# A change to a kernel

A Trainium2 kernel in Tile for eight cores. Each change is traced through the code before it is run; then its result is given, and at the end why.

## The inputs

From the reference program:

~~~python
kernel_name = 'mk_seq_postln_d1_jaxref_r2_9bd3cb'
~~~

The reference program's inputs, by name, type and shape, before any split over the cores:

~~~text
L0_attn_x: bfloat16 [4, 2048, 512]
L0_attn_band_importance: bfloat16 [1, 1024]
L0_attn_Wq: bfloat16 [512, 512]
L0_attn_bq: bfloat16 [512]
L0_attn_Wk: bfloat16 [512, 512]
L0_attn_bk: bfloat16 [512]
L0_attn_Wv: bfloat16 [512, 512]
L0_attn_bv: bfloat16 [512]
L0_attn_Wo: bfloat16 [512, 512]
L0_attn_bo: bfloat16 [512]
L0_attn_gamma: bfloat16 [512]
L0_attn_beta: bfloat16 [512]
L0_ffn_weight: bfloat16 [512, 512]
~~~

## The kernel

This version passes the check below.

~~~python
import numpy as np
from contextlib import ExitStack
from concourse import mybir
import concourse.bass as bass
BF = mybir.dt.bfloat16
F16 = mybir.dt.float16
I32 = mybir.dt.int32
F32 = mybir.dt.float32
ACT = mybir.ActivationFunctionType
OP = mybir.AluOpType
AX = mybir.AxisListType
ET = mybir.EngineType
D = 512
L = 2048
LB = 1024
HG = 4
KT = 16
QBS = [(0, 256), (256, 256), (512, 256), (768, 128), (896, 128)]
SCALE = 1.0 / float(np.sqrt(32.0))
EPS = 1e-5
LANES = 2
SAFE = 60.0
RND = 192.0
RS = 1.0 / float(np.sqrt(512.0))
def input_shard_spec():
    return {"L0_attn_x": (("core_a", "core_b"), None, None)}
def _hadamard():
    h = np.array([[1.0]])
    while h.shape[0] < D:
        h = np.block([[h, h], [h, -h]])
    return h
class Jobs:
    STEP = 1810
    def __init__(self):
        self.items = []
        self.now = 0
        self.cur = 0
        self.done = set()
        self.dve = 0
        self.bank = 0
        self.spent = 0
        self.acc = 0
        self.holder = None
        self.pool = 0
    def add(self, name, gen, lane=None, cost=525, after=0, deps=()):
        self.items.append([name, gen, after, lane, cost, deps])
    def _step(self, item):
        if self.holder and item[4]:
            item = self.holder
        try:
            pe, evac, rest, item[4], *later = next(item[1])
        except StopIteration:
            self.done.add(item[0]); print("JOB", item[0], self.now/1000)
            self.items.remove(item)
            return
        self.spent += pe
        self.cur += pe
        if evac is None:
            self.holder = item
            item[2] = self.cur
            return
        self.holder = None if pe else self.holder
        self.dve = max(self.dve, self.cur + 100) + evac
        if pe:
            self.bank = self.dve + 150
        self.dve += rest
        item[2] = self.dve + 150 + sum(later)
    def begin(self, taken):
        self.now += self.STEP
        self.cur = self.now + taken
    def fill(self, limit, wait, cap):
        end = self.now + limit
        while True:
            lanes, pick, at = set(), None, end
            for it in self.items:
                if it[3] is not None and it[3] in lanes or not self.done.issuperset(it[5]):
                    continue
                lanes.add(it[3])
                if not it[4]:
                    if it[2] <= end and self.dve - self.cur <= cap:
                        pick, at = it, self.cur
                        break
                    continue
                if self.holder not in (None, it):
                    continue
                t = max(self.cur, it[2], self.bank)
                if t + it[4] <= end and t < at and t <= self.cur + wait and self.dve - t - it[4] <= cap + 300:
                    pick, at = it, t
            if pick is None:
                break
            self.cur = at
            self._step(pick)
    def need(self, name):
        while name not in self.done:
            self._step(next(it for it in self.items if it[0] == name))
    def flush(self):
        while self.items:
            self._step(self.items[0])
def kernel(tc, ins, outs):
    nc = tc.nc
    x = ins["L0_attn_x"]
    out = outs[0][:, :, :].flatten_outer_dims().rearrange("(r i p) d -> i p r d", r=8, p=128)
    ident_d = nc.inline_tensor(np.eye(128).astype(mybir.dt.np(BF)), name="ident_c")
    had_d = nc.inline_tensor(_hadamard().astype(mybir.dt.np(F16)), name="hada_c")
    with ExitStack() as st:
        E = st.enter_context
        cst = E(tc.sbuf_pool(name="cst", bufs=1))
        pp = E(tc.sbuf_pool(name="pp", bufs=12))
        wk = E(tc.sbuf_pool(name="wk", bufs=1))
        sm = E(tc.sbuf_pool(name="sm", bufs=4))
        gt = E(tc.sbuf_pool(name="gt", bufs=2))
        S_ps = E(tc.psum_pool(name="S_ps", bufs=3))
        A_ps = E(tc.psum_pool(name="A_ps", bufs=1))
        X_ps = E(tc.psum_pool(name="X_ps", bufs=1))
        manual = tc.manual_schedule(engines={ET.PE, ET.Activation, ET.DVE, ET.Pool, ET.SP})
        manual.__enter__()
        V, A, G, T = nc.vector, nc.scalar, nc.gpsimd, nc.tensor
        ident = cst.tile([128, 128], BF, name="ident")
        xr = cst.tile([128, 8, D], BF, name="xr")
        wf = cst.tile([128, 4, D], BF, name="wf")
        mwork = gt.tile([128, 8, D], BF, name="every")
        bcol = cst.tile([128, 3, 4], BF, name="bcol")
        wT = {n: cst.tile([128, 4, D], BF, name="wT_" + n) for n in "kqvof"}
        xT = cst.tile([128, 4, L], BF, name="xT")
        wkey = {"k": "L0_attn_Wk", "q": "L0_attn_Wq", "v": "L0_attn_Wv", "o": "L0_attn_Wo"}
        half = nc.sync.partition_id() % 2
        start = [half * 1024, 1024 - half * 1024]
        def load_wT(n, a, b):
            nc.sync.dma_start_transpose(out=wT[n][:, :, a:b], in_=ins[wkey[n]][a:b, :])
        def load_xT(a, b):
            o, r = a // 1024, a % 1024
            nc.sync.dma_start_transpose(out=xT[:, :, a:b], in_=x[0, bass.ds(start[o] + r, b - a), :])
        nc.scalar.dma_start(out=ident[:], in_=ident_d[:, :])
        wkq = gt.tile([128, 8, D], BF, name="every")
        for i, n in enumerate("kqv"):
            nc.scalar.dma_start(out=wkq[:, i, :], in_=ins[wkey[n]][0:128, :])
        work = mwork[0:1, 0:3, :].rearrange("p a d -> p (a d)")
        nc.gpsimd.dma_start(out=work[:, 0:LB], in_=ins["L0_attn_band_importance"][:, :])
        for i, nm in enumerate(("L0_attn_bk", "L0_attn_bq", "L0_attn_bv")):
            nc.gpsimd.dma_start(out=bcol[:, i, :], in_=ins[nm][:].rearrange("(c p) -> p c", p=128))
        ident16 = cst.tile([128, 128], F16, name="ident16")
        load_xT(0, 256)
        load_xT(256, 512)
        load_xT(512, 1024)
        load_xT(1024, 1536)
        load_xT(1536, 2048)
        for n in "kqv":
            load_wT(n, 128, 512)
        load_wT("o", 0, 512)
        nc.sync.dma_start(out=wf[:], in_=ins["L0_ffn_weight"][:, :].rearrange("(c p) d -> p c d", p=128))
        nc.sync.dma_start(out=xr[:], in_=x[0, bass.ds(start[0], 1024), :].rearrange("(t p) d -> p t d", p=128))
        hada_t = cst.tile([128, 4, D], F16, name="hada_t")
        nc.sync.dma_start(out=hada_t[:], in_=had_d[:, :].rearrange("(c p) d -> p c d", p=128))
        bc = cst.tile([128, 3, D], BF, name="bc")
        gamma, beta, bo_b = bc[:, 0, :], bc[:, 1, :], bc[:, 2, :]
        for i, nm in enumerate(("L0_attn_gamma", "L0_attn_beta", "L0_attn_bo")):
            nc.sync.dma_start(out=bc[:, i, :], in_=ins[nm][:].rearrange("(a d) -> a d", a=1).broadcast_to([128, D]))
        kT = cst.tile([128, HG, L], BF, name="kT")
        qT = cst.tile([128, HG, 1024], BF, name="qT")
        v = cst.tile([128, KT, 16, 33], BF, name="v")
        mcol = cst.tile([128, KT], F32, name="mcol")
        one = cst.tile([1, 1], BF, name="one")
        G.memset(one[:], 1.0)
        epst = cst.tile([128, 1], F32, name="epst")
        G.memset(epst[:], EPS)
        neghalf = cst.tile([128, 2], F32, name="neghalf")
        G.memset(neghalf[:], -0.5)
        G.tensor_copy(ident16[:], ident[:])
        bqk = cst.tile([128, 2, 4], F32, name="bqk")
        wide = [False]
        def side(dt):
            if wide[0]:
                t = S_ps.tile([128, 1024], F32, name="S")
                f = t[:, 0:512]
            else:
                t = X_ps.tile([128, 512], F32, name="side")
                f = t[:, :]
            return f if dt == F32 else f.bitcast(dt)
        def f_tr(oc):
            def g():
                ps = side(BF)
                for c in range(4):
                    T.transpose(ps[:, c * 128:(c + 1) * 128], wf[:, oc, c * 128:(c + 1) * 128], ident[:])
                V.tensor_copy(wT["f"][:, :, oc * 128:(oc + 1) * 128], ps[:, 0:512].rearrange("p (c k) -> p c k", c=4))
                yield 280, 330, 0, 0
            return g()
        def proj_job(n, hg, a, b, act=False):
            dst, bi = (kT, 0) if n == "k" else (qT, 1)
            def g():
                ps = side(F32)[:, 0:b - a]
                for c in range(4):
                    T.matmul(ps, lhsT=wT[n][:, c, hg * 128:(hg + 1) * 128], rhs=xT[:, c, a:b], start=c == 0, stop=c == 3)
                    if c == 1 and b - a == 512:
                        yield 525, None, 0, 525
                if act:
                    A.activation(dst[:, hg, a:b], ps, ACT.Identity, bias=bqk[:, bi, hg:hg + 1])
                else:
                    V.tensor_scalar(dst[:, hg, a:b], ps, bqk[:, bi, hg:hg + 1], None, op0=OP.add)
                yield b - a, 600, 0, 0
            return g()
        def v_job(hg, k4):
            def g():
                ps = side(F32)
                for i in range(4):
                    kt = k4 * 4 + i
                    for c in range(4):
                        T.matmul(ps[:, i * 128:(i + 1) * 128], lhsT=xT[:, c, kt * 128:(kt + 1) * 128], rhs=wT["v"][:, c, hg * 128:(hg + 1) * 128], start=c == 0, stop=c == 3)
                    if i == 1:
                        yield 550, None, 0, 550
                V.tensor_tensor(v[:, k4 * 4:(k4 + 1) * 4, hg * 4:(hg + 1) * 4, 0:32], ps.rearrange("p (i h d) -> p i h d", i=4, h=4),
                                mcol[:, k4 * 4:(k4 + 1) * 4].unsqueeze(2).unsqueeze(3).broadcast_to([128, 4, 4, 32]), op=OP.mult)
                yield 550, 600, 0, 0
            return g()
        keep = mwork[0:1, 5:7, :].rearrange("p a d -> p (a d)")
        def mask_top():
            top = cst.tile([1, 8], BF, name="top8")
            G.memset(work[:, LB:LB + 8], 3.0e38)
            V.max(out=top[:], in_=work[:, 0:LB])
            V.memset(top[:, 3:8], 3.0e38)
            V.match_replace(out=work[:, 0:LB + 8], in_to_replace=top[:], in_values=work[:, 0:LB + 8], imm_value=-3.3e38)
            V.tensor_scalar(keep, work[:, 0:LB], -3.2e38, None, op0=OP.is_gt)
        def mask_job():
            ps = side(F32)
            for kt in range(8):
                T.matmul(ps[:, kt:kt + 1], lhsT=keep[:, kt * 128:(kt + 1) * 128], rhs=one[:], start=True, stop=True)
            mnat = cst.tile([128, 24], F32, name="mnat")
            V.memset(mnat[:], 1.0)
            V.tensor_copy(mnat[:, 0:8], ps[:, 0:8])
            V.tensor_copy(mnat[:, 16:24], ps[:, 0:8])
            hv = V.partition_id() % 2
            V.tensor_copy(mcol[:], mnat[:, bass.ds(hv * 8, 16)])
            G.tensor_copy(v[:, :, :, 32], mcol[:].unsqueeze(2).broadcast_to([128, KT, 16]))
            yield 560, 600, 300, 0
        top2 = cst.tile([128, 2, 4], F32, name="top2")
        ones4 = cst.tile([128, 4], BF, name="ones4")
        G.memset(ones4[:], 0.0)
        for h in range(4):
            G.memset(ones4[32 * h:32 * h + 32, h:h + 1], 1.0)
        def bound_job(hg):
            sq = [wk.tile([128, 1024], BF, name="sq%d" % i) for i in range(3)]
            for i in range(3):
                src = qT[:, hg, :] if i == 2 else kT[:, hg, i * 1024:(i + 1) * 1024]
                G.tensor_tensor(sq[i][:], src, src, op=OP.mult)
            J.pool = max(J.pool, J.dve) + 6300
            yield 0, 0, 0, 700, J.pool - J.dve + 400
            ps = side(F32)
            for i in range(24):
                T.matmul(ps[:, i * 4:(i + 1) * 4], lhsT=sq[i // 8][:, (i % 8) * 128:(i % 8 + 1) * 128], rhs=ones4[:], start=True, stop=True)
            V.tensor_reduce(top2[:, 0, hg:hg + 1], ps[:, 0:64], axis=AX.X, op=OP.max)
            V.tensor_reduce(top2[:, 1, hg:hg + 1], ps[:, 64:96], axis=AX.X, op=OP.max)
            yield 700, 500, 0, 0
        flag = cst.tile([1, 1], I32, name="flag")
        def flag_job():
            mine = cst.tile([128, 2], F32, name="mine")
            V.tensor_reduce(mine[:], top2[:], axis=AX.X, op=OP.max)
            every = cst.tile([128, 8, 2], F32, name="tops")
            with tc.collective(replica_groups=[list(range(8))], shared_outs=[every[:]], sems=1) as cc:
                (recv,) = cc.sems
                cc.remote_dma_broadcast_einops(every[:], mine[:], remote_sem=recv, repeat="R p f -> S p R f")
                cc.wait_inc(recv, 16, acquire=[every[:]])
            yield 0, 0, 200, 0, 15000
            m2 = cst.tile([128, 2], BF, name="m2")
            with nc.allow_low_precision("a bound with a wide margin"):
                V.tensor_reduce(m2[:], every[:].rearrange("p r f -> p f r"), axis=AX.X, op=OP.max)
            yield 0, 0, 200, 200
            ps = side(F32)
            for i in range(2):
                T.matmul(ps[0:1, i * 128:(i + 1) * 128], lhsT=m2[:, i:i + 1], rhs=ident[:], start=True, stop=True)
            t2 = cst.tile([1, 4], F32, name="t2")
            V.tensor_reduce(t2[:, 0:2], ps[0:1, 0:256].rearrange("p (i k) -> p i k", i=2), axis=AX.X, op=OP.max)
            V.tensor_tensor(t2[:, 2:3], t2[:, 0:1], t2[:, 1:2], op=OP.mult)
            V.tensor_scalar(t2[:, 3:4], t2[:, 2:3], (SAFE / SCALE) ** 2, None, op0=OP.is_le)
            V.tensor_scalar(flag[:], t2[:, 3:4], -1.0, 1.0, op0=OP.mult, op1=OP.add)
            yield 200, 400, 500, 0
        J = Jobs()
        wide[0] = True
        junk = cst.tile([128, 512], BF, name="junk")
        V.memset(junk[:], 0.0)
        jexp = sm.tile([128, 1], F32, name="jexp")
        A.preload_act_table_set("natural_log_exp_and_others")
        A.activation(jexp[:], junk[:, 0:1], ACT.Exp)
        acc = [A_ps.tile([128, 512], F32, name="acc")]
        def warm(n):
            for _ in range(n):
                T.matmul(acc[0][:, 264:512], lhsT=ident[:], rhs=junk[:, 0:248], start=True, stop=True, skip_group_check=True)
        def w_first(i, n):
            ps = side(BF)
            for c in range(4):
                T.transpose(ps[:, c * 128:(c + 1) * 128], wkq[:, i, c * 128:(c + 1) * 128], ident[:])
            A.copy(wT[n][:, :, 0:128], ps[:, 0:512].rearrange("p (c k) -> p c k", c=4))
        for _ in range(5):
            T.matmul(acc[0][:], lhsT=junk[:, 0:128], rhs=junk[:], start=True, stop=True)
        w_first(0, "k")
        w_first(1, "q")
        warm(4)
        G.tensor_copy(bqk[:], bcol[:, 0:2, :])
        mask_top()
        for g in (proj_job("k", 0, 0, 256, True), proj_job("q", 0, 0, 256, True)):
            for _ in g:
                pass
        w_first(2, "v")
        warm(2)
        J.add("k0a", proj_job("k", 0, 256, 512))
        J.done.add("k00")
        J.add("mask", mask_job())
        J.add("v00", v_job(0, 0))
        J.add("k01", proj_job("k", 0, 512, 1024))
        J.add("v01", v_job(0, 1))
        J.add("k02", proj_job("k", 0, 1024, 1536))
        J.add("v02", v_job(0, 2))
        J.add("k03", proj_job("k", 0, 1536, 2048))
        J.add("v03", v_job(0, 3))
        J.add("q0b", proj_job("q", 0, 256, 512))
        J.add("q0c", proj_job("q", 0, 512, 1024))
        J.add("b0", bound_job(0), lane="b", cost=0, deps=["k0%d" % i for i in range(4)] + ["q0b", "q0c"])
        cb = cst.tile([128, D], F32, name="cb")
        def o_job():
            bvr = wk.tile([128, 4, 128], BF, name="bvr", tag="tr0")
            G.tensor_copy(bvr[:], bcol[:, 2, :].unsqueeze(2).broadcast_to([128, 4, 128]))
            J.pool = max(J.pool, J.dve) + 700
            yield 0, 0, 0, 1050, J.pool - J.dve + 400
            ps = side(F32)
            for c in range(4):
                T.matmul(ps, lhsT=bvr[:, c, :], rhs=wT["o"][:, c, :], start=c == 0, stop=c == 3)
            V.tensor_tensor(cb[:], ps, bo_b, op=OP.add)
            yield 1050, 600, 0, 0
        def f_job():
            for oc in range(4):
                wq = wf
                s = sm.tile([128, 4], F32, name="fs")
                V.tensor_reduce(s[:, 0:1], wq[:, oc, :], axis=AX.X, op=OP.add, apply_absolute_value=True)
                V.tensor_scalar(s[:, 1:2], s[:, 0:1], 1.0 / D, 1e-5, op0=OP.mult, op1=OP.max)
                V.tensor_scalar(s[:, 2:3], s[:, 1:2], 0.5, None, op0=OP.mult)
                V.tensor_scalar(s[:, 3:4], s[:, 1:2], -0.5, None, op0=OP.mult)
                a = wk.tile([128, D], BF, name="qq0")
                b = wk.tile([128, D], BF, name="qq1")
                V.tensor_scalar(a[:], wq[:, oc, :], s[:, 2:3], s[:, 1:2], op0=OP.is_gt, op1=OP.mult)
                V.tensor_scalar(b[:], wq[:, oc, :], s[:, 3:4], s[:, 1:2], op0=OP.is_lt, op1=OP.mult)
                V.tensor_tensor(wq[:, oc, :], a[:], b[:], op=OP.subtract)
                yield 0, 0, 2400, 280
                yield from f_tr(oc)
        for hg in range(1, 4):
            J.add("k%d0" % hg, proj_job("k", hg, 0, 512))
            J.add("q%da" % hg, proj_job("q", hg, 0, 512))
            J.add("v%d0" % hg, v_job(hg, 0))
            for i in range(1, 4):
                J.add("k%d%d" % (hg, i), proj_job("k", hg, i * 512, (i + 1) * 512))
                J.add("v%d%d" % (hg, i), v_job(hg, i))
            J.add("q%dc" % hg, proj_job("q", hg, 512, 1024))
            J.add("b%d" % hg, bound_job(hg), lane="b", cost=0, deps=["k%d%d" % (hg, i) for i in range(4)] + ["q%da" % hg, "q%dc" % hg])
            if hg == 2:
                J.add("o", o_job(), cost=0, after=45000)
                J.add("f", f_job(), cost=0, after=45000)
        ctx = {}
        tail = [False]
        def rstd(mv, n):
            r = sm.tile([128, 2], F32, name="rstd")
            if tail[0]:
                A.activation(r[:, 0:n], mv[:, 0:n, 1], ACT.Ln, bias=epst[:])
                A.activation(r[:, 0:n], r[:, 0:n], ACT.Exp, scale=-0.5)
            else:
                G.tensor_scalar(r[:, 0:n], mv[:, 0:n, 1], EPS, None, op0=OP.add)
                G.tensor_tensor(r[:, 0:n], r[:, 0:n], neghalf[:], op=OP.pow) if n == 2 else G.tensor_tensor(r[:, 0:1], r[:, 0:1], neghalf[:, 0:1], op=OP.pow)
            return [r[:, k:k + 1] for k in range(n)]
        def after_rstd():
            J.pool = max(J.pool, J.dve + 100) + 1000
            return J.pool - J.dve + 100
        def stats(src, mv):
            s6 = sm.tile([128, 6], F32, name="s6")
            V.bn_stats(out=s6[:], in_=src)
            V.bn_aggr(out=mv, in_=s6[:])
        def send(t, o):
            every = gt.tile([128, 8, D], BF, name="every")
            with tc.collective(replica_groups=[list(range(8))], shared_outs=[every[:]], sems=1) as cc:
                (recv,) = cc.sems
                cc.remote_dma_broadcast_einops(every[:], o, remote_sem=recv, repeat="R p f -> S p R f")
                cc.wait_inc(recv, 16, acquire=[every[:]])
            nc.sync.dma_start(out=out[t], in_=every[:])
        def send_halves(t, o):
            ev = [gt.tile([128, 8, D], BF, name="every")[:, 0:4, :].rearrange("p a (b d) -> p (a b) d", b=2) for _ in range(2)]
            with tc.collective(replica_groups=[list(range(8))], shared_outs=ev, sems=2) as cc:
                for h in range(2):
                    cc.remote_dma_broadcast_einops(ev[h], o[:, h * 256:(h + 1) * 256], remote_sem=cc.sems[h], repeat="R p f -> S p R f")
                for h in range(2):
                    cc.wait_inc(cc.sems[h], 16, acquire=[ev[h]])
            for h in range(2):
                nc.sync.dma_start(out=out[t][:, :, h * 256:(h + 1) * 256], in_=ev[h])
        def post_job(t0, n, cx, xrow, emit, ahead=None):
            def w(shape, dt, nm, tag=None):
                tag = tag or nm
                return [wk.tile(shape, dt, name=nm + str((t0 + k) % 4), tag=tag + str((t0 + k) % 4)) for k in range(n)]
            def moments(nm):
                return sm.tile([128, 2, 2], F32, name=nm)
            K = range(n)
            xa = w([128, D], F32, "xa")
            y, z = w([128, D], F32, "y"), w([128, D], F32, "z")
            for k in K:
                G.tensor_tensor(xa[k][:], xrow(k), cb[:], op=OP.add)
            mv1, mv2, mv3 = moments("mv1"), moments("mv2"), moments("mv3")
            cT = w([128, 4, 128], BF, "cT", "tr")
            def turn(k, c0, c1):
                ps = side(BF)
                for c in range(c0, c1):
                    T.transpose(ps[:, c * 128:(c + 1) * 128], cx[:, k, c * 128:(c + 1) * 128], ident[:])
                V.tensor_copy(cT[k][:, c0:c1, :], ps[:, c0 * 128:c1 * 128].rearrange("p (c k) -> p c k", c=c1 - c0))
            def times_wo(k, ps, c):
                T.matmul(ps, lhsT=cT[k][:, c, :], rhs=wT["o"][:, c, :], start=c == 0, stop=c == 3)
            if ahead:
                turn(0, 0, 3)
                yield 0, 0, 0, 0
                ps = side(F32)
                for c in range(2):
                    times_wo(0, ps, c)
                yield 0, 0, 0, 0
                times_wo(0, ps, 2)
                turn(0, 3, 4)
                warm(2)
            else:
                for k in K:
                    turn(k, 0, 4)
                    yield 280, 330, 0, 280 if k < n - 1 else 525
            for k in K:
                if not ahead:
                    ps = side(F32)
                    for c in range(3):
                        times_wo(k, ps, c)
                        if c == 1:
                            yield 525, None, 0, 525
                times_wo(k, ps, 3)
                if ahead:
                    warm(ahead[0])
                V.tensor_tensor(y[k][:], ps, xa[k][:], op=OP.add)
                G.tensor_tensor(xa[k][:], xrow(k), beta, op=OP.add)
                stats(y[k][:], mv1[:, k, :])
                yield 525, 650, 950, 525 if k < n - 1 else 0
            r1 = rstd(mv1, n)
            yield 0, 0, 0, 0, after_rstd()
            for k in K:
                V.scalar_tensor_tensor(y[k][:], y[k][:], mv1[:, k, 0:1], gamma, op0=OP.subtract, op1=OP.mult)
                V.scalar_tensor_tensor(z[k][:], y[k][:], r1[k], xa[k][:], op0=OP.mult, op1=OP.add)
                stats(z[k][:], mv2[:, k, :])
                yield 0, 0, 2400, 0
            r2 = rstd(mv2, n)
            yield 0, 0, 0, 0, after_rstd()
            x1 = w([128, D], F16, "x1")
            for k in K:
                V.tensor_scalar(x1[k][:], z[k][:], mv2[:, k, 0:1], r2[k], op0=OP.subtract, op1=OP.mult)
            yield 0, 0, 470 * n, 280
            zT = w([128, 4, 128], F16, "zT", "tr")
            for k in K:
                ps = side(F16)
                for c in range(4):
                    T.transpose(ps[:, c * 128:(c + 1) * 128], x1[k][:, c * 128:(c + 1) * 128], ident16[:])
                V.tensor_copy(zT[k][:], ps[:, 0:512].rearrange("p (c k) -> p c k", c=4))
                yield 280, 330, 0, 280 if k < n - 1 else 525
            f = [sm.tile([128, 4], F32, name="f4") for _ in K]
            qq = w([128, D], BF, "qq")
            for k in K:
                ps = side(F32)
                for c in range(4):
                    T.matmul(ps, lhsT=zT[k][:, c, :], rhs=hada_t[:, c, :], start=c == 0, stop=c == 3)
                    if c == 1:
                        yield 525, None, 0, 525
                if ahead:
                    warm(ahead[1])
                V.tensor_reduce(f[k][:, 0:1], ps, axis=AX.X, op=OP.max, apply_absolute_value=True)
                V.tensor_scalar(f[k][:, 1:2], f[k][:, 0:1], 1.0 / 7.0, 1e-5 / (7.0 * RS), op0=OP.mult, op1=OP.max)
                V.reciprocal(f[k][:, 2:3], f[k][:, 1:2])
                V.tensor_scalar(qq[k][:], ps, f[k][:, 2:3], RND, op0=OP.mult, op1=OP.add)
                V.tensor_scalar(f[k][:, 3:4], f[k][:, 1:2], RS, None, op0=OP.mult)
                yield 525, 2050, 70, 525 if k < n - 1 else 280
            qTt = w([128, 4, 128], BF, "qTt", "tr")
            for k in K:
                ps = side(BF)
                for c in range(4):
                    T.transpose(ps[:, c * 128:(c + 1) * 128], qq[k][:, c * 128:(c + 1) * 128], ident[:])
                V.tensor_scalar(qTt[k][:], ps[:, 0:512].rearrange("p (c k) -> p c k", c=4), RND, 7.0, op0=OP.subtract, op1=OP.min)
                yield 280, 450, 0, 280 if k < n - 1 else 525
            for k in K:
                ps = side(F32)
                for c in range(4):
                    T.matmul(ps, lhsT=qTt[k][:, c, :], rhs=wT["f"][:, c, :], start=c == 0, stop=c == 3)
                    if c == 1:
                        yield 525, None, 0, 525
                V.scalar_tensor_tensor(y[k][:], ps, f[k][:, 3:4], x1[k][:], op0=OP.mult, op1=OP.add)
                stats(y[k][:], mv3[:, k, :])
                yield 525, 650, 950, 525 if k < n - 1 else 0
            r3 = rstd(mv3, n)
            yield 0, 0, 0, 0, after_rstd()
            o = w([128, D], BF, "o", "qq")
            for k in K:
                for part in (slice(0, 256), slice(256, 512)) if ahead else (slice(0, 512),):
                    V.tensor_scalar(o[k][:, part], y[k][:, part], mv3[:, k, 0:1], r3[k], op0=OP.subtract, op1=OP.mult)
            J.pool = max(J.pool, J.dve) + 4000 * n
            yield 0, 0, 470 * n, 0
            for k in K:
                emit(k, o[k][:])
            yield 0, 0, 0, 0
        J.add("flag", flag_job(), lane="flag", cost=0, deps=["b0", "b1", "b2", "b3"])
        order = [(0, 0), (0, 1), (0, 2), (1, 0), (1, 1), (2, 0), (3, 0), (2, 1), (3, 1), (1, 2), (2, 2), (3, 2)] + [(hg, qb) for qb in (3, 4) for hg in range(4)]
        steps = []
        for hg, qb in order:
            nk = 512 // QBS[qb][1]
            for k0 in range(0, KT, nk):
                steps.append((hg, qb, k0, nk))
        P = {}
        def qk(s):
            hg, qb, k0, nk = steps[s]
            q0, qn = QBS[qb]
            if hg == 0 and qb == 0 and k0 < 4:
                if k0 == 2:
                    J.need("k0a")
            else:
                J.need("k%d%d" % (hg, (k0 + nk - 1) // 4))
            if (hg, qb) != (0, 0):
                J.need("q%d%s" % (hg, ("b" if hg == 0 else "a") if q0 + qn <= 512 else "c"))
            Sx = [S_ps.tile([128, 1024], F32, name="S") for _ in range(2)]
            for k in range(nk):
                kt = k0 + k
                for h in range(4):
                    T.matmul(Sx[h // 2][:, (h % 2) * 512 + k * qn:(h % 2) * 512 + (k + 1) * qn], lhsT=kT[32 * h:32 * h + 32, hg, kt * 128:(kt + 1) * 128],
                             rhs=qT[32 * h:32 * h + 32, hg, q0:q0 + qn], start=True, stop=True, tile_position=(32 * h, 0))
            for hh in range(2):
                p = pp.tile([128, 1024], BF, name="p")
                A.activation(p[:], Sx[hh][:], ACT.Exp, scale=SCALE)
                P[s, hh] = p
        def av(s):
            hg, qb, k0, nk = steps[s]
            q0, qn = QBS[qb]
            if k0 == 0 and s:
                acc[0] = A_ps.tile([128, 512], F32, name="acc")
            nq = qn // 128
            a = acc[0][:, 0:nq * 132].rearrange("p (t h d) -> p t h d", t=nq, h=4)
            J.need("v%d%d" % (hg, k0 // 4))
            for k, h in [(k, hh + h) for hh in (0, 2) for k in range(nk) for h in range(2)] if s == N - 1 else [(k, h) for k in range(nk) for h in range(4)]:
                kt = k0 + k
                for t in range(nq):
                    o = (h % 2) * 512 + k * qn + t * 128
                    T.matmul(a[:, t, h, :], lhsT=P[s, h // 2][:, o:o + 128], rhs=v[:, kt, hg * 4 + h, :],
                             start=kt == 0 and t == 0 and h == 0, stop=kt == KT - 1, skip_group_check=True)
            if k0 + nk == KT:
                if hg == 0:
                    ctx[qb] = wk.tile([128, nq, D], BF, name="ctx%d" % qb)
                rc = sm.tile([128, 2, 4], F32, name="rc")
                V.reciprocal(rc[:, 0:nq, :], a[:, :, :, 32])
                V.tensor_tensor(ctx[qb][:, :, hg * 128:(hg + 1) * 128].rearrange("p t (h d) -> p t h d", h=4), a[:, :, :, 0:32],
                                rc[:, 0:nq, :].unsqueeze(3).broadcast_to([128, nq, 4, 32]), op=OP.mult)
                if hg == 3:
                    J.need("o")
                    J.need("f")
                    for t in range(q0 // 128, q0 // 128 + nq):
                        if t < 7:
                            J.add("post%d" % t, posts(t, qb), lane="post%d" % (t % LANES), cost=280)
        def posts(t, qb, ahead=None):
            k = t - QBS[qb][0] // 128
            return post_job(t, 1, ctx[qb][:, k:k + 1, :], lambda k: xr[:, t, :], lambda k, o: (send_halves if ahead else send)(t, o), ahead)
        def ends(s):
            return steps[s][2] + steps[s][3] == KT
        def warm_keep(s):
            J.spent -= 350
            if steps[s][2] + steps[s][3] < KT:
                while J.spent < -300 and J.cur < J.now + 1500:
                    T.matmul(acc[0][:, 264:512], lhsT=ident[:], rhs=junk[:, 0:248], start=False, stop=True, skip_group_check=True)
                    J.spent += 130
                    J.cur += 130
            J.spent = max(min(J.spent, 400), -400)
        N = len(steps)
        nav = 0
        first = {0: ("k0a", "mask"), 1: ("v00", "k01"), 2: ("v01",), 3: ("k02",), 4: ("v02",), 5: ("k03",), 6: ("v03",)}
        qk(0)
        for n in first.pop(0):
            J.need(n)
        for s in range(N):
            if s == 6:
                wide[0] = False
            if s + 1 < N:
                qk(s + 1)
            if s >= N - 2:
                if s == N - 2:
                    while J.items:
                        J._step(J.items[0])
                    tail[0] = True
                    last = posts(7, 4, (44, 9))
                    unsafe = nc.values_load(flag[0:1, 0:1], min_val=0, max_val=1)
                    next(last)
            for n in first.pop(s + 1, ()):
                J.need(n)
                if n[0] == "k":
                    warm(2)
            J.begin(500)
            k = 0
            if s < 8:
                while nav + 6 - s // 3 <= s + 1 and k < 2:
                    av(nav)
                    nav += 1
                    k += 1
                J.bank = J.dve = J.cur
                J.fill(2000, 2000, 1200)
            else:
                behind = nav < s - 2
                cap = 500 if any(ends(a) for a in range(nav, min(nav + 2, N))) else 1000
                J.fill(2020 - (410 if behind else 0), 250, cap)
                while nav < s and (J.cur + 410 <= J.now + 1950 or nav < s - 2):
                    if steps[nav][2] == 0 and J.cur < J.acc and nav >= s - 2:
                        break
                    av(nav)
                    nav += 1
                    J.cur += 410
                    if ends(nav - 1):
                        J.dve = J.acc = max(J.dve, J.cur) + 600
                J.fill(2020, 2000, cap)
                if s < N - 3:
                    warm_keep(nav - 1)
        while nav < N:
            if nav == N - 1:
                next(last)
            av(nav)
            nav += 1
        wide[0] = True
        for _ in last:
            pass
        manual.__exit__(None, None, None)
        wide[0] = False
        with tc.If(unsafe > 0):
            again = xT[:, 0:2, :].rearrange("p c (a d) -> p (c a) d", d=D)
            mrow = xT[:, 2, :]
            V.memset(mrow, 0.0)
            mcb = sm.tile([128, KT], BF, name="mcb")
            V.tensor_copy(mcb[:], mcol[:])
            for i in range(4):
                ps = side(F32)
                for k in range(4):
                    T.matmul(ps[0:1, k * 128:(k + 1) * 128], lhsT=mcb[:, i * 4 + k:i * 4 + k + 1], rhs=ident[:], start=True, stop=True)
                V.tensor_scalar(mrow[0:1, i * 512:(i + 1) * 512], ps[0:1, :], 1.0, 3.0e38, op0=OP.subtract, op1=OP.mult)
            onerow = junk[:, 0:128]
            V.memset(onerow[0:1, :], 1.0)
            with tc.For_i(0, 8, 1) as t:
                cxf = wk.tile([128, 1, D], BF, name="cxf", tag="ctx3")
                qs = wk.tile([128, HG, 128], BF, name="qs", tag="ctx4")
                V.tensor_copy(qs[:], qT[:, :, bass.ds(t * 128, 128)])
                for hd in range(16):
                    hg, h = hd // 4, hd % 4
                    S = [S_ps.tile([128, 1024], F32, name="S") for _ in range(2)]
                    m = sm.tile([128, 4], F32, name="rowmax")
                    for i in range(2):
                        for u in range(2):
                            o = S[i][:, u * 512:(u + 1) * 512]
                            a = i * 1024 + u * 512
                            T.matmul(o, lhsT=onerow, rhs=mrow[:, a:a + 512], start=True, stop=False)
                            T.matmul(o, lhsT=qs[32 * h:32 * h + 32, hg, :], rhs=kT[32 * h:32 * h + 32, hg, a:a + 512], start=False, stop=True, tile_position=(32 * h, 0))
                        V.tensor_reduce(m[:, i:i + 1], S[i][:], axis=AX.X, op=OP.max)
                    V.tensor_tensor(m[:, 2:3], m[:, 0:1], m[:, 1:2], op=OP.max)
                    V.tensor_scalar(m[:, 3:4], m[:, 2:3], -SCALE, None, op0=OP.mult)
                    a = A_ps.tile([128, 512], F32, name="acc")
                    for i in range(2):
                        p = pp.tile([128, 1024], BF, name="p")
                        A.activation(p[:], S[i][:], ACT.Exp, scale=SCALE, bias=m[:, 3:4])
                        ps = side(BF)
                        for k in range(8):
                            T.transpose(ps[:, k * 128:(k + 1) * 128], p[:, k * 128:(k + 1) * 128], ident[:])
                        pT = pp.tile([128, 1024], BF, name="p")
                        V.tensor_copy(pT[:], ps)
                        for k in range(8):
                            T.matmul(a[:, 0:33], lhsT=pT[:, k * 128:(k + 1) * 128], rhs=v[:, i * 8 + k, hd, :], start=i == 0 and k == 0, stop=i == 1 and k == 7)
                    rc = sm.tile([128, 1], F32, name="rc1")
                    V.reciprocal(rc[:], a[:, 32:33])
                    V.tensor_scalar(cxf[:, 0, hd * 32:(hd + 1) * 32], a[:, 0:32], rc[:], None, op0=OP.mult)
                for _ in post_job(0, 1, cxf, lambda k: xr[:, bass.ds(t, 1), :].rearrange("p a d -> p (a d)"),
                                  lambda k, o: V.tensor_copy(again[:, bass.ds(t, 1), :].rearrange("p a d -> p (a d)"), o)):
                    pass
            for t in range(8):
                o = wk.tile([128, D], BF, name="again", tag="qq%d" % (t % 4))
                V.tensor_copy(o[:], again[:, t, :])
                send(t, o[:])
~~~

## The check

Each version is built for the chip and then run in the instruction-level simulator with its race detector on. The run must end, and the outputs must be finite and agree with the reference within bounds. A version can fail by a data race, a semaphore race, a deadlock, NaN or inf, wrong values, a read of memory that it has not written, or a refusal by the build. The simulator fills memory that was never written with NaN and refuses most reads of bytes that still belong to an earlier tile. Tile gives a tile its slot at its first write; tiles of one tag take their slots in the order in which the code first writes them, while other ready work may be reordered; a deadlock over slots is found when the kernel is built.

## Change 1, to the kernel above

~~~diff
--- before.py
+++ after.py
@@ -558,12 +558,18 @@
             return steps[s][2] + steps[s][3] == KT
         def warm_keep(s):
             J.spent -= 350
-            if steps[s][2] + steps[s][3] < KT:
-                while J.spent < -300 and J.cur < J.now + 1500:
-                    T.matmul(acc[0][:, 264:512], lhsT=ident[:], rhs=junk[:, 0:248], start=False, stop=True, skip_group_check=True)
-                    J.spent += 130
-                    J.cur += 130
-            J.spent = max(min(J.spent, 400), -400)
+            to = acc[0]
+            if ends(s):
+                if J.holder or J.bank > J.cur:
+                    return
+                to = None
+            while J.spent < -50 and J.cur < J.now + 1600:
+                if to is None:
+                    to = X_ps.tile([128, 512], F32, name="side")
+                T.matmul(to[:, 264:512], lhsT=ident[:], rhs=junk[:, 0:248], start=to is not acc[0], stop=True, skip_group_check=True)
+                J.spent += 120
+                J.cur += 110
+            J.spent = max(min(J.spent, 100), -400)
         N = len(steps)
         nav = 0
         first = {0: ("k0a", "mask"), 1: ("v00", "k01"), 2: ("v01",), 3: ("k02",), 4: ("v02",), 5: ("k03",), 6: ("v03",)}
~~~

### Trace

1. The diff has one hunk, the body of `warm_keep(s)`.
   - `to = acc[0]` is the default target, in the A_ps bank, columns 264:512.
   - For an ending step it returns if `J.holder or J.bank > J.cur`; otherwise `to = None`.
   - The loop limits become `J.spent < -50` and `J.now + 1600`, with increments 120 and 110.
   - When `to` is None the loop takes a new `X_ps.tile(..., name="side")`, pool tag "side", bufs=1.
   - The matmul writes `to[:, 264:512]` with `start=to is not acc[0]`.
   - The final clamp of `J.spent` goes from 400 to 100, and the early return skips it.

2. Operands and banks. `ident` is [128,128] BF and `junk[:, 0:248]` is BF zeros, memset before the loop. The output is 248 fp32 columns, 264 to 511, inside one 2 KiB bank.
   - PSUM holds three S tiles of two banks, one acc and one side: 6+1+1 = 8 banks.
   - Does the new tile need a ninth bank? The name is "side", as in `side()`. Pools here share by name: `S_ps.tile(..., name="S")` is bound to `t`, to a list in `qk` and to `S`, and eight banks would not hold those as separate tags. The new tile therefore uses the same single slot, and no space is added.

3. The non-ending branch. `warm_keep(nav - 1)` runs only in the `else` of `if s < 8`, with `s < N - 3`.
   - At s=7 the condition `nav + 6 - s // 3 <= s + 1` is nav+4 <= 8, so several av steps are done by then and nav-1 is not negative.
   - If step nav-1 does not end, `acc[0]` is its live accumulator. Its data lies in columns 0 to nq*132-1, at most 263. The warm columns begin at 264.
   - `start` is False here, because `to is acc[0]`. Would True have cleared the bits of the open group? The Trainium skill on PSUM says `first_mm` clears bits over the whole bank for the quadrants written, so False is essential, and the expression gives it.
   - Columns 264:512 receive zeros, and no line reads them. More of these matmuls change nothing in columns 0:264.

4. Middle trip of the loop. With J.spent = -350 and J.cur = J.now+1200: the matmuls leave spent at -230, -110 and 10, so three trips. Both variables only rise, so the loop ends.

5. The ending branch. The av group has stopped, and DVE's `V.reciprocal(rc...)` and `V.tensor_tensor` read acc. Could the warm matmul hit that bank while DVE reads it? `to` is None and becomes an X_ps tile, so the acc bank is left alone. `start` evaluates to True on the side tile.

6. Is a side tile open in some paused generator when the new one takes the slot? That would be a slot cycle: the new tile's first write would wait on a release that needs later PE instructions of the old tile. Pauses with `ps` live:
   - `proj_job` with 512 columns: `yield 525, None, 0, 525`.
   - `v_job` at i == 1: `yield 550, None, 0, 550`.
   - `post_job` at c == 1 in the Wo, Hadamard and f matmuls, each with None.

   In `_step`, `evac is None` sets `self.holder = item`, and the early return in `warm_keep` tests it.

7. Can the holder be cleared while its tile is still open? `self.holder = None if pe else self.holder` clears only on a step with PE work. With a holder set, `if self.holder and item[4]: item = self.holder` redirects every item whose next cost is nonzero.
   - So a clearing step by another job would need cost 0 and pe > 0. Each cost-0 step is checked.
   - `bound_job` first step is pe 0, then next cost 700. `o_job` first is pe 0, then 1050. `f_job` quantising is pe 0, then 280, and `f_tr` returns next cost 0 into another pe-0 step.
   - `flag_job` is 0, then 0, then 200 before its matmuls.
   - `post_job`: the rstd, normalise and emit steps are pe 0, and x1 hands over 280 before the transposes.

   No cost-0 step has PE work, so the holder is exact.

8. The `ahead` variant yields `0, 0, 0, 0` with `ps` open, which would not set holder. Its generator `last` is created and first stepped at s == N-2. `warm_keep` stops before N-3, so they never meet.

9. `wide[0]` is True until s == 6. A job paused then may hold an S tile; the new side tile is in X_ps and touches no S bank.

10. Slot ordering without a holder. Every access of the previous side tile has then been written earlier in the code, the DVE or ScalarE evacuation included. The new matmul on PE waits for that release, and every dependency points backward in program order, so no cycle forms. `J.bank > J.cur` is only a time estimate; the semaphore comes from Tile's release.
    - The next `side()` user writes after the warm tile, whose only accessors are PE matmuls. The Trainium skill on TensorE states that matmuls start and complete in program order.
    - Does stale content reach a consumer? Consumers write their columns with `start=True` or by transposes before reading them: v_job covers 0:512, bound_job 0:96, flag_job 0:256 of partition 0. The bits left by the warm matmul cannot cause accumulation.

11. Changed estimates. `J.spent` feeds only `warm_keep`. `J.cur` is reset by `J.begin`, but `need` inside `qk` uses the value before that, so `J.dve` may move by about a hundred units and reorder some jobs.
    - Is any order unsafe? Lanes keep post t and t+4 sequential, since both have the same t % 2. Two lanes hold at most two of the four `sm` slots per name, and `deps` and `need` guard the data. Reordering jobs therefore keeps producers first.
    - The unclamped early return only lets `J.spent` drift lower, and the time bound still limits the loop.

12. Weighing. The riskiest new access is the `start=True` write into the single side slot at a step's end. It is closed by `if J.holder or J.bank > J.cur: return` together with the holder bookkeeping of step 7. The accumulator bank is protected by `start=to is not acc[0]`. No fault remains, so the forecast is a pass. The remaining doubt is a reordering through the altered time estimates.

Verdict before the run: it passes the check (chance of passing: 90 in 100).

### Result

The version passed the check.

## Why change 1 passed

A near version read memory that it had not written, or went out of bounds:

~~~text
concourse.bass_interp.WorkerFailure: Worker process crashed during simulation: 2 (exit code 1), 5 (exit code 1), 6 (exit code 1), 7 (exit code 1), 8 (exit code 1)
Worker 2 raised RuntimeError: Attempt to read data for psum tensor side_3631 (id: 249) accessed memory that's potentially conflicting with
- side_3515 (line 176, id: 242)
(The other workers' errors are in this exception's `raised`, and on stderr.)
~~~

From that version to this one:

~~~diff
--- before.py
+++ after.py
@@ -567,5 +567,5 @@
                 if to is None:
                     to = X_ps.tile([128, 512], F32, name="side")
-                T.matmul(to[:, 264:512], lhsT=ident[:], rhs=junk[:, 0:248], start=False, stop=True, skip_group_check=True)
+                T.matmul(to[:, 264:512], lhsT=ident[:], rhs=junk[:, 0:248], start=to is not acc[0], stop=True, skip_group_check=True)
                 J.spent += 120
                 J.cur += 110
~~~

The easiest place to break is the fresh tile that an ending step takes: `to = X_ps.tile([128, 512], F32, name="side")`. The tag has one slot (`bufs=1`), so its bank still holds the previous side tile's data, and earlier matmuls there can have left their bits set. The Trainium skill's PSUM page gives the rule: a matmul without `first_mm` adds where the bit is set, and so reads the old value; with it, the bank's bits are cleared and the output overwrites.

The passing line uses `start=to is not acc[0]`. That is True on the side tile, so the first write reads nothing old. It is False on `acc[0]`, where True would clear the bits of the open group in columns 0 to 263. There the group's own first matmul, `start=kt == 0 and t == 0 and h == 0`, has already cleared the bank, so columns 264:512 begin with an overwrite by zeros.

The near version had `start=False` for both targets, the only difference. Its message reports a read for `side_3631` in memory conflicting with `side_3515`, an earlier side tile. That is the accumulate reading the old tile's bytes. No printed line reads columns 264:512 of the warm tile, so harm on a chip is unlikely; not run.

A paused holder's open tile is kept out by `if J.holder or J.bank > J.cur: return`.

The trace in hindsight. The forecast was right. Steps 6 to 8 decided it: no side tile is open when the new one takes the slot, because `self.holder = item` is set at each half-way yield that gives `None`, and the early return tests it. Step 5 records that `start` "evaluates to True on the side tile", and step 3 explains why it must be False on `acc[0]`. The reverse is missing: nowhere is it said that False on a fresh side tile would read an earlier tile's bytes, the fault that the near version shows. On stale content, step 10 looks only at later consumers of the bank.

The pass settles, for the simulator, the doubt in step 12 over a reordering through altered time estimates.

Step 11 is false in one clause. The early return does not only let `J.spent` drift lower: it also skips the upper clamp of 100, so a surplus from job work can stay above it. The "about a hundred units" in that step is unsupported too: at an ending step the old code ran no warm matmul, and three trips as in step 4 move `J.cur` by 330. Neither point changes the verdict, because these values only set the number of warm matmuls and the order of jobs and `av` steps.

To carry over. When a filler matmul may target either an open accumulation bank or a freshly taken PSUM tile, check its start flag for each: False keeps the open group's bits, but on a fresh tile it can accumulate onto the previous tile's bytes.
